# A change to a kernel

A Trainium2 kernel in raw Bass. Each change is traced through the code before it is run; then its result is given, and at the end why.

## The inputs

From the reference program:

~~~python
kernel_name = 'mk_gnn_preln_d1_gnn_r8_38d407'
_drawn_inputs = setup_inputs
def setup_inputs(seed: int=0):
    np.random.seed(seed)
    _w = jnp.asarray
    def _rec_inputs():
        import jax
        import jax.numpy as jnp
        _gk = jax.random.key(seed)
        x = -0.0001006 + 1 * jax.random.normal(jax.random.fold_in(_gk, 1), (6250, 96), jnp.float32)
        _s = jax.random.randint(jax.random.fold_in(_gk, 2), (50000,), 0, 6250, jnp.int32)
        _d = jax.random.randint(jax.random.fold_in(_gk, 3), (50000,), 0, 6250, jnp.int32)
        _loop = jnp.arange(6250, dtype=jnp.int32)
        src = jnp.concatenate([_s, _d, _loop])
        dst = jnp.concatenate([_d, _s, _loop])
        _o = jnp.argsort(dst, stable=True)
        src = src[_o]
        dst = dst[_o]
        edge_attr_96 = 5.93493e-05 + 1.00006 * jax.random.normal(jax.random.fold_in(_gk, 11), (106250, 96), jnp.float32)
        return (x, src, dst, edge_attr_96)
    x, src, dst, edge_attr_96 = _rec_inputs()
    def _L0_gnn_setup():
        import jax, jax.numpy as jnp
        import numpy as np
        N_NODES = 6250
        N_EDGES = 100000
        NIN = 96
        NOUT = 96
        key = jax.random.key(seed)
        ks = jax.random.split(key, 10)
        s = 1.0 / np.sqrt(NIN)
        so = 1.0 / np.sqrt(NOUT)
        return {'x': jax.random.normal(ks[0], (N_NODES, NIN), dtype=jnp.float32), 'edge_index': jax.random.randint(ks[1], (2, N_EDGES), 0, N_NODES, dtype=jnp.int64), 'edge_attr': jax.random.normal(ks[2], (N_EDGES, NIN), dtype=jnp.float32), 'W_edge': jax.random.uniform(ks[3], (NIN, NIN), jnp.float32, -s, s), 'b_edge': jax.random.uniform(ks[4], (NIN,), jnp.float32, -s, s), 'eps': jnp.zeros((), dtype=jnp.float32), 'W1': jax.random.uniform(ks[5], (NOUT, NIN), jnp.float32, -s, s), 'b1': jax.random.uniform(ks[6], (NOUT,), jnp.float32, -s, s), 'W2': jax.random.uniform(ks[7], (NOUT, NOUT), jnp.float32, -so, so), 'b2': jax.random.uniform(ks[8], (NOUT,), jnp.float32, -so, so)}
    _L0_gnn_all = _L0_gnn_setup()
    _L0_gnn_in = {k: v for k, v in _L0_gnn_all.items() if k in ('W_edge', 'b_edge', 'eps', 'W1', 'b1', 'W2', 'b2')}
    del _L0_gnn_all
    return {'x': x, 'src': src, 'dst': dst, 'edge_attr_96': edge_attr_96, 'L0_gnn_W_edge': _L0_gnn_in['W_edge'], 'L0_gnn_b_edge': _L0_gnn_in['b_edge'], 'L0_gnn_eps': _L0_gnn_in['eps'], 'L0_gnn_W1': _L0_gnn_in['W1'], 'L0_gnn_b1': _L0_gnn_in['b1'], 'L0_gnn_W2': _L0_gnn_in['W2'], 'L0_gnn_b2': _L0_gnn_in['b2']}
def setup_inputs(seed=0):
    import zlib
    import numpy as np
    out = dict(_drawn_inputs(seed))
    spreads = {}
    factors = {'L0_gnn_b1': 6.168}
    for name, (base, spread) in spreads.items():
        noise = np.random.default_rng([zlib.crc32(name.encode()), seed]).standard_normal(out[name].shape)
        drawn = base * np.exp(spread * noise) if base else spread * noise
        out[name] = jnp.asarray(drawn.astype(out[name].dtype))
    for name, factor in factors.items():
        out[name] = (out[name] * factor).astype(out[name].dtype)
    return out
~~~

## The kernel

This version passes the check below.

~~~python
from contextlib import ExitStack
import numpy as np
import concourse.bass as bass
from concourse import mybir
ALU = mybir.AluOpType
ACT = mybir.ActivationFunctionType
F32 = mybir.dt.float32
I32 = mybir.dt.int32
AX = mybir.AxisListType
EDGE_TILE = 128
SIDE_TILES = 10
SIDES = 2
HALF_TILES = 5
WINDOW = 128
BANK = 512
LN_EPS = 1e-5
LAST_SIDES = (8, 7)
SLOTS = 2
NODE_PARTS = 125
NODE_RUN = 5
LN_COLS = 10
LN_SPLIT = 20
BASE_COLS = 4
FIRST_BURST = 8
BOUND_ROWS = 96
Z_SPLIT = 320
def engine_spread(parts):
    whole = parts - parts % 16
    return [(0, whole)] + ([(whole, parts)] if whole < parts else [])
def batch_plan(tiles):
    rest = tiles - SIDES * sum(LAST_SIDES)
    assert rest % (SIDES * SIDE_TILES) == 0
    return [SIDE_TILES] * (rest // (SIDES * SIDE_TILES)) + list(LAST_SIDES)
def gnn_layer(nc, x, edge_t, src_tiles, dst_tiles, dst_rows, w_edge_t, b_edge,
              eps, w1_t, b1, w2_t, b2, out):
    N, D = x.shape
    E = edge_t.shape[1]
    TILES, TAIL = E // EDGE_TILE, E % EDGE_TILE
    plan = batch_plan(TILES)
    BATCHES = len(plan)
    LAST = BATCHES - 1
    side = plan
    tiles_of = [SIDES * m for m in side]
    MOST = max(tiles_of)
    first_tile = [sum(tiles_of[:c]) for c in range(BATCHES)]
    halves = [[(s, t, min(t + HALF_TILES, n)) for s in range(SIDES) for t in range(0, n, HALF_TILES)] for n in side]
    adds_to = [sum(len(h) for h in halves[:c]) for c in range(BATCHES + 1)]
    half_at = [{(s, t0): i for i, (s, t0, _) in enumerate(h)} for h in halves]
    gathers_to = [{(s, t0): sum(t1 - u0 for k in range(c % SLOTS, c + 1, SLOTS) for (u, u0, t1) in halves[k]
                                if (u, u0) == (s, t0)) for (s, t0, _) in halves[c]} for c in range(BATCHES)]
    NP, RUN = NODE_PARTS, NODE_RUN
    BLOCK = NP * RUN
    BLOCKS = N // BLOCK
    COLS = N // NP
    base_steps = [(j, min(j + BASE_COLS, COLS)) for j in range(0, COLS, BASE_COLS)]
    BASES = len(base_steps)
    LN_CHUNKS = COLS // LN_COLS
    z_parts = [(0, Z_SPLIT), (Z_SPLIT, BLOCK)]
    assert sum(tiles_of) == TILES
    assert N == BLOCKS * BLOCK and COLS % LN_COLS == 0 and SIDES * BATCHES <= BOUND_ROWS
    assert 0 < TAIL and HALF_TILES * D <= BANK and (RUN - 1) * D + WINDOW <= BANK and BASE_COLS * NP <= BANK
    spread = engine_spread(NP)
    h_table = nc.dram_tensor("h_table", (N, D), F32, kind="Internal").ap()
    with ExitStack() as ctx:
        def sb(name, shape, dt=F32):
            return ctx.enter_context(nc.sbuf_tensor(name, shape, dt))
        def psum(name, shape, dt=F32):
            return ctx.enter_context(nc.psum_tensor(name, shape, dt))
        def sem(name):
            return ctx.enter_context(nc.semaphore(name))
        x_all = sb("x_all", [NP, COLS * D])
        h_all = sb("h_all", [NP, COLS * D])
        hidden = sb("hidden", [D + 1, N])
        stats = sb("stats", [NP, COLS, 6])
        raw_stats = sb("raw_stats", [128, SIDES * SIDE_TILES, 6])
        LN_ALL = COLS + SIDES * SIDE_TILES
        mean2 = sb("mean2", [128, LN_ALL])
        gap = sb("gap", [128, LN_ALL])
        spread2 = sb("spread2", [128, LN_ALL])
        std = sb("std", [128, LN_ALL])
        rstd = sb("rstd", [128, LN_ALL])
        shift = sb("shift", [128, LN_ALL])
        eps_col = sb("eps_col", [128, 1])
        acc = sb("acc", [D, N + WINDOW])
        scale_eps = sb("scale_eps", [D, 1])
        scale_one_eps = sb("scale_one_eps", [D, 1])
        w_edge = sb("w_edge", [D + 1, D])
        w1 = sb("w1", [D, D])
        b1_col = sb("b1_col", [D, 1])
        w2 = sb("w2", [D + 1, WINDOW])
        ident = sb("ident", [128, 128])
        iota_sb = sb("iota_sb", [128, WINDOW])
        first_last = sb("first_last", [BOUND_ROWS, 2])
        bounds_f = sb("bounds_f", [128, 2 * BOUND_ROWS])
        span_f = sb("span_f", [1, 3 * BOUND_ROWS // 2])
        bounds_i = sb("bounds_i", [1, 5 * BOUND_ROWS // 2], I32)
        src_all = sb("src_all", [128, TILES + 1], I32)
        dst_all = sb("dst_all", [128, TILES + 1], I32)
        dst_rel = sb("dst_rel", [128, TILES + 4])
        edge_in = [sb(f"edge_in{b}", [D + 1, MOST * EDGE_TILE]) for b in range(SLOTS)]
        gathered = [sb(f"gathered{b}", [128, SIDES * SIDE_TILES * D]) for b in range(SLOTS)]
        msg = [sb(f"msg{b}", [128, MOST * D]) for b in range(2)]
        select = sb("select", [128, MOST, WINDOW])
        edge_tail_in = sb("edge_tail_in", [D + 1, TAIL])
        tail_gathered = sb("tail_gathered", [TAIL, D])
        msg_tail = sb("msg_tail", [TAIL, D])
        dst_by_row = sb("dst_by_row", [BOUND_ROWS, dst_rows.shape[1]], I32)
        edge_ps = [[psum(f"edge_ps{s}{i}", [128, BANK]) for i in range(2)] for s in range(SIDES)]
        prep_ps = [psum(f"prep_ps{s}", [128, BANK]) for s in range(2)]
        agg_ps = psum("agg_ps", [128, BANK])
        const_ps = psum("const_ps", [128, BANK])
        src_first_in = sem("src_first_in")
        src_rest_in = sem("src_rest_in")
        x_in = [sem(f"x_in{c}") for c in range(LN_CHUNKS)]
        dst_in = sem("dst_in")
        dst_rows_in = sem("dst_rows_in")
        weights_in = sem("weights_in")
        ident_made = sem("ident_made")
        iota_made = sem("iota_made")
        consts_copied = sem("consts_copied")
        ones_set = sem("ones_set")
        hidden_ones_set = sem("hidden_ones_set")
        dve_step = sem("dve_step")
        var_ready = sem("var_ready")
        std_done = sem("std_done")
        norm_ready = sem("norm_ready")
        h_done = sem("h_done")
        table_stored = sem("table_stored")
        raw_var_ready = sem("raw_var_ready")
        raw_std_done = sem("raw_std_done")
        raw_norm_ready = sem("raw_norm_ready")
        raw_h_done = sem("raw_h_done")
        bounds_min_max = sem("bounds_min_max")
        bounds_spread = sem("bounds_spread")
        bounds_ready = sem("bounds_ready")
        h_turned = sem("h_turned")
        base_put = sem("base_put")
        x_again_in = sem("x_again_in")
        edges_in = [sem(f"edges_in{b}") for b in range(SLOTS)]
        gather_in = [[[sem(f"gather_in{b}{s}{i}") for i in range(2)] for s in range(SIDES)] for b in range(SLOTS)]
        tail_in = sem("tail_in")
        tail_gather_in = sem("tail_gather_in")
        tail_edge_done = sem("tail_edge_done")
        tail_added = sem("tail_added")
        tail_relu_done = sem("tail_relu_done")
        edge_done = sem("edge_done")
        added = sem("added")
        relu_done = sem("relu_done")
        select_made = sem("select_made")
        agg_done = sem("agg_done")
        side_summed = sem("side_summed")
        acc_summed = sem("acc_summed")
        offsets_made = sem("offsets_made")
        acc_final = sem("acc_final")
        z_done = sem("z_done")
        mlp_relu_done = sem("mlp_relu_done")
        mlp2_done = sem("mlp2_done")
        result_done = sem("result_done")
        stored = sem("stored")
        x_dram = x.rearrange("(p j) d -> p (j d)", p=NP)
        table_dram = h_table.rearrange("(p j) d -> p (j d)", p=NP)
        x_by_block = x.rearrange("(w p i) d -> p w (i d)", p=NP, i=RUN)
        out_dram = out.rearrange("(w p i) d -> p w (i d)", p=NP, i=RUN)
        x_blocks = h_all[:].rearrange("p (w c) -> p w c", w=BLOCKS)
        hidden_nodes = hidden[:].rearrange("f (w p i) -> f w i p", p=NP, i=RUN)
        acc_nodes = acc[:, 0:N].rearrange("f (p j) -> f j p", p=NP)
        iota_ps = const_ps[:, 0:WINDOW]
        base_banks = [agg_ps, prep_ps[0], prep_ps[1]]
        tail_ps = prep_ps[0][:, 0:D]
        bounds_ps = prep_ps[1][:, 0:2 * BOUND_ROWS]
        z_banks = [[agg_ps, prep_ps[0]], [prep_ps[1], const_ps]]
        def chunk_of(c):
            return slice(c * LN_COLS * D, (c + 1) * LN_COLS * D)
        def edges_of(c):
            return edge_t[:, first_tile[c] * EDGE_TILE:(first_tile[c] + tiles_of[c]) * EDGE_TILE]
        N_WEIGHTS = 7
        block = ctx.enter_context(nc.Block())
        @block.sync
        def _(sp):
            sp.dma_start(src_all[:, 0:tiles_of[0]], src_tiles[:, 0:tiles_of[0]]).then_inc(src_first_in, 16)
            for c in range(LN_CHUNKS):
                for a, b in spread:
                    sp.dma_start(x_all[a:b, chunk_of(c)], x_dram[a:b, chunk_of(c)]).then_inc(x_in[c], 16)
            sp.dma_start(src_all[:, tiles_of[0]:TILES + 1], src_tiles[:, tiles_of[0]:TILES + 1]).then_inc(src_rest_in, 16)
            sp.dma_start(dst_all[:], dst_tiles).then_inc(dst_in, 16)
            for c in range(SLOTS):
                sp.dma_start(edge_in[c][0:D, 0:tiles_of[c] * EDGE_TILE], edges_of(c)).then_inc(edges_in[c], 16)
            for c in range(LN_CHUNKS):
                sp.wait_ge(h_done, c + 1)
                for a, b in spread:
                    sp.dma_start(table_dram[a:b, chunk_of(c)], h_all[a:b, chunk_of(c)]).then_inc(table_stored, 16)
            for c in range(SLOTS, BATCHES):
                sp.wait_ge(edge_done, c - SLOTS + 1)
                n = tiles_of[c] * EDGE_TILE
                sp.dma_start(edge_in[c % SLOTS][0:D, 0:n], edges_of(c)).then_inc(edges_in[c % SLOTS], 16)
            sp.wait_ge(table_stored, 16 * len(spread) * LN_CHUNKS)
            sp.wait_ge(base_put, BASES)
            for a, b in spread:
                sp.dma_start(x_blocks[a:b, :, :], x_by_block[a:b, :, :]).then_inc(x_again_in, 16)
            for c in range(BLOCKS):
                sp.wait_ge(result_done, c + 1)
                for a, b in spread:
                    sp.dma_start(out_dram[a:b, c, :], x_blocks[a:b, c, :]).then_inc(stored, 16)
            sp.wait_ge(stored, 16 * BLOCKS * len(spread))
        @block.gpsimd
        def _(pool):
            nc.gpsimd.memset(ident[:], 0.0).then_inc(ident_made, 1)
            pool.wait_ge(ident_made, 1)
            nc.gpsimd.affine_select(out=ident[:], in_=ident[:], compare_op=ALU.not_equal, fill=1.0, base=0,
                                    pattern=[[-1, 128]], channel_multiplier=1).then_inc(ident_made, 1)
            nc.gpsimd.iota(iota_sb[:], [[1, WINDOW]], base=0, channel_multiplier=0,
                           allow_small_or_imprecise_dtypes=True).then_inc(iota_made, 1)
            def gather(table, c, s, t):
                at = (s * SIDE_TILES + t) * D
                tile = first_tile[c] + s * side[c] + t
                nc.gpsimd.indirect_dma_start(
                    out=gathered[c % SLOTS][:, at:at + D], out_offset=None, in_=table,
                    in_offset=bass.IndirectOffsetOnAxis(ap=src_all[:, tile:tile + 1], axis=0),
                ).then_inc(gather_in[c % SLOTS][s][t // HALF_TILES], 16)
            pool.wait_ge(src_first_in, 16)
            first = [(s, t) for s in range(SIDES) for t in range(side[0])]
            for s, t in first[:FIRST_BURST]:
                gather(x, 0, s, t)
            pool.wait_ge(norm_ready, 2)
            for s, t in first[FIRST_BURST:]:
                gather(x, 0, s, t)
            pool.wait_ge(src_rest_in, 16)
            pool.wait_ge(table_stored, 16 * len(spread) * LN_CHUNKS)
            nc.gpsimd.indirect_dma_start(
                out=tail_gathered[:], out_offset=None, in_=h_table,
                in_offset=bass.IndirectOffsetOnAxis(ap=src_all[0:TAIL, TILES:TILES + 1], axis=0),
            ).then_inc(tail_gather_in, 16)
            for c in range(1, BATCHES):
                for s, t0, t1 in halves[c]:
                    if c >= SLOTS:
                        pool.wait_ge(added, adds_to[c - SLOTS] + half_at[c - SLOTS][(s, t0)] + 1)
                    for t in range(t0, t1):
                        gather(h_table, c, s, t)
        @block.scalar
        def _(act):
            act.dma_start(w_edge[0:D, :], w_edge_t).then_inc(weights_in, 16)
            act.dma_start(w_edge[D:D + 1, :], b_edge.rearrange("(a d) -> a d", a=1)).then_inc(weights_in, 16)
            act.dma_start(scale_eps[:], eps.rearrange("(a b) -> a b", a=1).broadcast_to((D, 1))).then_inc(weights_in, 16)
            act.dma_start(dst_by_row[:], dst_rows).then_inc(dst_rows_in, 16)
            act.dma_start(w1[:], w1_t).then_inc(weights_in, 16)
            act.dma_start(b1_col[:], b1.rearrange("(d a) -> d a", a=1)).then_inc(weights_in, 16)
            act.dma_start(w2[0:D, 0:D], w2_t).then_inc(weights_in, 16)
            act.dma_start(w2[D:D + 1, 0:D], b2.rearrange("(a d) -> a d", a=1)).then_inc(weights_in, 16)
            act.dma_start(edge_tail_in[0:D, :], edge_t[:, TILES * EDGE_TILE:E]).then_inc(tail_in, 16)
            act.wait_ge(iota_made, 1)
            nc.scalar.copy(iota_ps, iota_sb[:]).then_inc(consts_copied, 1)
            def norm(k, c0, c1):
                cols = slice(c0 * LN_COLS, c1 * LN_COLS)
                act.wait_ge(var_ready, k + 1)
                nc.scalar.activation(std[0:NP, cols], spread2[0:NP, cols], ACT.Sqrt, bias=eps_col[0:NP, :],
                                     scale=1.0 / D).then_inc(std_done, 1)
                act.wait_ge(norm_ready, k + 1)
                for c in range(c0, c1):
                    for col in range(c * LN_COLS, (c + 1) * LN_COLS):
                        at = slice(col * D, (col + 1) * D)
                        last = nc.scalar.activation(h_all[:, at], x_all[:, at], ACT.Relu,
                                                    bias=shift[0:NP, col:col + 1], scale=rstd[0:NP, col:col + 1])
                    last.then_inc(h_done, 1)
            norm(0, 0, LN_SPLIT // LN_COLS)
            norm(1, LN_SPLIT // LN_COLS, LN_CHUNKS)
            act.wait_ge(raw_var_ready, 1)
            nc.scalar.activation(std[:, COLS:LN_ALL], spread2[:, COLS:LN_ALL], ACT.Sqrt,
                                 bias=eps_col[:], scale=1.0 / D).then_inc(raw_std_done, 1)
            act.wait_ge(raw_norm_ready, 1)
            for k in range(SIDES * SIDE_TILES):
                tile = gathered[0][:, k * D:(k + 1) * D]
                col = slice(COLS + k, COLS + k + 1)
                last = nc.scalar.activation(tile, tile, ACT.Relu, bias=shift[:, col], scale=rstd[:, col])
            last.then_inc(raw_h_done, 1)
            for c in range(BATCHES):
                for i, (s, t0, t1) in enumerate(halves[c]):
                    act.wait_ge(added, adds_to[c] + i + 1)
                    part = msg[c % 2][:, (s * side[c] + t0) * D:(s * side[c] + t1) * D]
                    nc.scalar.activation(part, part, ACT.Relu).then_inc(relu_done, 1)
                if c == 1:
                    act.wait_ge(tail_added, 1)
                    nc.scalar.activation(msg_tail[:], msg_tail[:], ACT.Relu).then_inc(tail_relu_done, 1)
            act.wait_ge(hidden_ones_set, 1)
            for c in range(BLOCKS):
                for i, (n0, n1) in enumerate(z_parts):
                    act.wait_ge(z_done, len(z_parts) * c + i + 1)
                    nc.scalar.activation(hidden[0:D, c * BLOCK + n0:c * BLOCK + n1], z_banks[c % 2][i][0:D, 0:n1 - n0],
                                         ACT.Relu, bias=b1_col[:, 0:1]).then_inc(mlp_relu_done, 1)
        @block.tensor
        def _(pe):
            def edge_features(c):
                pe.wait_ge(edges_in[c % SLOTS], 16 * (c // SLOTS + 1))
                for i, (s, t0, t1) in enumerate(halves[c]):
                    if c >= 1:
                        before = half_at[c - 1][(s, t0)]
                        pe.wait_ge(added, adds_to[c - 1] + before + 1)
                    for t in range(t0, t1):
                        tile = s * side[c] + t
                        mm = pe.matmul(edge_ps[s][t0 // HALF_TILES][:, (t - t0) * D:(t - t0 + 1) * D],
                                       edge_in[c % SLOTS][:, tile * EDGE_TILE:(tile + 1) * EDGE_TILE], w_edge[:],
                                       start=True, stop=True)
                mm.then_inc(edge_done, 1)
            pe.wait_ge(ident_made, 2)
            for k, (j0, j1) in enumerate(base_steps):
                pe.wait_ge(h_done, (j1 - 1) // LN_COLS + 1)
                if k >= len(base_banks):
                    pe.wait_ge(base_put, k - len(base_banks) + 1)
                for j in range(j0, j1):
                    mm = pe.transpose(base_banks[k % len(base_banks)][0:D, (j - j0) * NP:(j - j0 + 1) * NP],
                                      h_all[:, j * D:(j + 1) * D], ident[0:NP, 0:NP])
                mm.then_inc(h_turned, 1)
            pe.wait_ge(base_put, BASES)
            pe.wait_ge(bounds_min_max, 2)
            for k in range(2):
                mm = pe.matmul(bounds_ps[:, k * BOUND_ROWS:(k + 1) * BOUND_ROWS],
                               first_last[:, k:k + 1].broadcast_to((BOUND_ROWS, 128)),
                               ident[0:BOUND_ROWS, 0:BOUND_ROWS], start=True, stop=True)
            mm.then_inc(bounds_spread, 1)
            pe.wait_ge(weights_in, 16 * N_WEIGHTS)
            pe.wait_ge(ones_set, 1)
            pe.wait_ge(tail_in, 16)
            pe.matmul(tail_ps[0:TAIL, :], edge_tail_in[:], w_edge[:], start=True, stop=True).then_inc(tail_edge_done, 1)
            edge_features(0)
            window = pe.alloc_register("pe_window")
            pe.reg_mov(window, 1)
            def sum_windows(c):
                if c == 0:
                    pe.wait_ge(bounds_ready, 2)
                span = pe.value_load(bounds_i[0:1, 2 * BOUND_ROWS + c:2 * BOUND_ROWS + c + 1], min_val=0, max_val=N - 1)
                pe.wait_ge(relu_done, adds_to[c + 1])
                if c == LAST:
                    pe.wait_ge(tail_relu_done, 1)
                with pe.Fori(0, span + 1, WINDOW):
                    this_window = pe.snap(window)
                    pe.wait_ge(select_made, this_window)
                    pe.wait_ge(acc_summed, this_window)
                    for s in range(SIDES):
                        tail = c == LAST and s == SIDES - 1
                        for t in range(side[c]):
                            tile = s * side[c] + t
                            mm = pe.matmul(agg_ps[0:D, s * WINDOW:(s + 1) * WINDOW], msg[c % 2][:, tile * D:(tile + 1) * D],
                                           select[:, tile, :], start=(t == 0), stop=(t == side[c] - 1 and not tail))
                        if tail:
                            mm = pe.matmul(agg_ps[0:D, s * WINDOW:(s + 1) * WINDOW], msg_tail[:],
                                           select[0:TAIL, tiles_of[c], :], start=False, stop=True)
                    mm.then_inc(agg_done, 1)
                    pe.reg_add(window, window, 1)
            for c in range(BATCHES):
                if c >= 1:
                    sum_windows(c - 1)
                if c + 1 < BATCHES:
                    if c == 0:
                        pe.wait_ge(ones_set, 2)
                    edge_features(c + 1)
            sum_windows(LAST)
            def hidden_sums(c):
                if c >= 2:
                    pe.wait_ge(mlp_relu_done, len(z_parts) * (c - 1))
                for i, (n0, n1) in enumerate(z_parts):
                    pe.matmul(z_banks[c % 2][i][0:D, 0:n1 - n0], w1[:], acc[:, c * BLOCK + n0:c * BLOCK + n1],
                              start=True, stop=True).then_inc(z_done, 1)
            pe.wait_ge(acc_final, 1)
            hidden_sums(0)
            for c in range(BLOCKS):
                if c + 1 < BLOCKS:
                    hidden_sums(c + 1)
                pe.wait_ge(mlp_relu_done, len(z_parts) * (c + 1))
                if c >= 4:
                    pe.wait_ge(result_done, c - 3)
                for i in range(RUN):
                    mm = pe.matmul(edge_ps[c % 2][c // 2 % 2][0:NP, i * D:i * D + WINDOW], hidden_nodes[:, c, i, :],
                                   w2[:], start=True, stop=True)
                mm.then_inc(mlp2_done, 1)
        @block.vector
        def _(dve):
            steps = [0]
            def ordered(instruction):
                steps[0] += 1
                instruction.then_inc(dve_step, 1)
                dve.wait_ge(dve_step, steps[0])
            nc.vector.memset(eps_col[:], LN_EPS)
            nc.vector.memset(w2[:, D:WINDOW], 0.0)
            nc.vector.memset(dst_rel[:, TILES + 1:TILES + 4], 0.0)
            nc.vector.memset(acc[:, N:N + WINDOW], 0.0).then_inc(acc_summed, 1)
            nc.vector.memset(edge_in[0][D:D + 1, :], 1.0)
            nc.vector.memset(edge_tail_in[D:D + 1, :], 1.0).then_inc(ones_set, 1)
            def combine(of, at, count, parts):
                cols = slice(at, at + count)
                nc.vector.tensor_tensor(gap[0:parts, cols], of[:, :, 1], of[:, :, 4], ALU.subtract)
                nc.vector.tensor_tensor(spread2[0:parts, cols], of[:, :, 2], of[:, :, 5], ALU.add)
                ordered(nc.vector.tensor_tensor(mean2[0:parts, cols], of[:, :, 1], of[:, :, 4], ALU.add))
                ordered(nc.vector.tensor_tensor(gap[0:parts, cols], gap[0:parts, cols], gap[0:parts, cols], ALU.mult))
                return nc.vector.scalar_tensor_tensor(spread2[0:parts, cols], gap[0:parts, cols], D / 4.0,
                                                      spread2[0:parts, cols], ALU.mult, ALU.add)
            def scale_and_shift(at, count, parts):
                cols = slice(at, at + count)
                ordered(nc.vector.reciprocal(rstd[0:parts, cols], std[0:parts, cols]))
                return nc.vector.scalar_tensor_tensor(shift[0:parts, cols], mean2[0:parts, cols], -0.5,
                                                      rstd[0:parts, cols], ALU.mult, ALU.mult)
            def chunk_stats(c):
                dve.wait_ge(x_in[c], 16 * len(spread))
                for col in range(c * LN_COLS, (c + 1) * LN_COLS):
                    last = nc.vector.bn_stats(stats[:, col, :], x_all[:, col * D:(col + 1) * D])
                return last
            chunk_stats(0)
            ordered(chunk_stats(1))
            combine(stats[:, 0:LN_SPLIT, :], 0, LN_SPLIT, NP).then_inc(var_ready, 1)
            chunk_stats(2)
            dve.wait_ge(std_done, 1)
            scale_and_shift(0, LN_SPLIT, NP).then_inc(norm_ready, 1)
            chunk_stats(3)
            ordered(chunk_stats(4))
            combine(stats[:, LN_SPLIT:COLS, :], LN_SPLIT, COLS - LN_SPLIT, NP).then_inc(var_ready, 1)
            dve.wait_ge(std_done, 2)
            scale_and_shift(LN_SPLIT, COLS - LN_SPLIT, NP).then_inc(norm_ready, 1)
            dve.wait_ge(dst_rows_in, 16)
            nc.vector.tensor_reduce(first_last[:, 0:1], dst_by_row[:], AX.X, ALU.min).then_inc(bounds_min_max, 1)
            nc.vector.tensor_reduce(first_last[:, 1:2], dst_by_row[:], AX.X, ALU.max).then_inc(bounds_min_max, 1)
            dve.wait_ge(weights_in, 16 * N_WEIGHTS)
            ordered(nc.vector.tensor_scalar(scale_one_eps[:], scale_eps[:], 1.0, None, ALU.add))
            nc.vector.memset(edge_in[1][D:D + 1, :], 1.0).then_inc(ones_set, 1)
            for k, (j0, j1) in enumerate(base_steps):
                n = (j1 - j0) * NP
                dve.wait_ge(h_turned, k + 1)
                nc.vector.tensor_scalar(acc_nodes[:, j0:j1, :],
                                        base_banks[k % len(base_banks)][0:D, 0:n].rearrange("f (j p) -> f j p", p=NP),
                                        scale_one_eps[:, 0:1], None, ALU.mult).then_inc(base_put, 1)
            dve.wait_ge(bounds_spread, 1)
            ordered(nc.vector.tensor_copy(bounds_f[:], bounds_ps))
            nc.vector.tensor_copy(bounds_i[:, 0:2 * BOUND_ROWS], bounds_ps[0:1, :]).then_inc(bounds_ready, 1)
            ordered(nc.vector.tensor_tensor(span_f[:, 0:BOUND_ROWS], bounds_f[0:1, BOUND_ROWS:2 * BOUND_ROWS],
                                            bounds_f[0:1, 0:BOUND_ROWS], ALU.subtract))
            pairs = span_f[:, 0:BOUND_ROWS].rearrange("p (c s) -> p c s", s=SIDES)
            ordered(nc.vector.tensor_reduce(span_f[:, BOUND_ROWS:BOUND_ROWS + BOUND_ROWS // 2], pairs, AX.X, ALU.max))
            nc.vector.tensor_copy(bounds_i[:, 2 * BOUND_ROWS:2 * BOUND_ROWS + BOUND_ROWS // 2],
                                  span_f[:, BOUND_ROWS:BOUND_ROWS + BOUND_ROWS // 2]).then_inc(bounds_ready, 1)
            dve.wait_ge(dst_in, 16)
            changes = [c for c in range(BATCHES) if c == 0 or side[c] != side[c - 1]] + [BATCHES]
            for c0, c1 in zip(changes, changes[1:]):
                n, sides = side[c0], (c1 - c0) * SIDES
                cols = slice(first_tile[c0], first_tile[c0] + sides * n)
                nc.vector.tensor_tensor(
                    dst_rel[:, cols].rearrange("p (g t) -> p g t", t=n),
                    dst_all[:, cols].rearrange("p (g t) -> p g t", t=n),
                    bounds_f[:, c0 * SIDES:c1 * SIDES].unsqueeze(2).broadcast_to((128, sides, n)), ALU.subtract)
            last_side = SIDES * BATCHES - 1
            nc.vector.tensor_scalar(dst_rel[:, TILES:TILES + 1], dst_all[:, TILES:TILES + 1],
                                    bounds_f[:, last_side:last_side + 1], None, ALU.subtract).then_inc(offsets_made, 1)
            def make_select(at, tiles):
                nc.vector.tensor_tensor(
                    select[:, 0:tiles, :],
                    iota_ps.unsqueeze(1).broadcast_to((128, tiles, WINDOW)),
                    dst_rel[:, bass.ds(at, tiles)].unsqueeze(2).broadcast_to((128, tiles, WINDOW)),
                    ALU.is_equal).then_inc(select_made, 1)
            for s, t0, t1 in halves[0]:
                dve.wait_ge(gather_in[0][s][t0 // HALF_TILES], 16 * gathers_to[0][(s, t0)])
                for k in range(s * SIDE_TILES + t0, s * SIDE_TILES + t1):
                    last = nc.vector.bn_stats(raw_stats[:, k, :], gathered[0][:, k * D:(k + 1) * D])
            ordered(last)
            combine(raw_stats[:], COLS, SIDES * SIDE_TILES, 128).then_inc(raw_var_ready, 1)
            dve.wait_ge(raw_std_done, 1)
            scale_and_shift(COLS, SIDES * SIDE_TILES, 128).then_inc(raw_norm_ready, 1)
            dve.wait_ge(consts_copied, 1)
            dve.wait_ge(offsets_made, 1)
            make_select(0, tiles_of[0])
            dve.wait_ge(raw_h_done, 1)
            window = dve.alloc_register("dve_window")
            dve.reg_mov(window, 1)
            over = dve.alloc_register("dve_over")
            below = dve.alloc_register("dve_below")
            node = [dve.alloc_register(f"dve_node{s}") for s in range(SIDES)]
            def add_sums(s, first, at):
                dve.reg_mov(node[s], first + at - N)
                dve.reg_alu(below, node[s], 31, ALU.logical_shift_right)
                dve.reg_mul(node[s], node[s], below)
                dve.reg_add(node[s], node[s], N)
                cols = bass.ds(dve.snap(node[s], min_val=0, max_val=N), WINDOW)
                return nc.vector.tensor_tensor(acc[:, cols], acc[:, cols], agg_ps[0:D, s * WINDOW:(s + 1) * WINDOW],
                                               ALU.add)
            def sum_windows(c):
                firsts = [dve.value_load(bounds_i[0:1, SIDES * c + s:SIDES * c + s + 1], min_val=0, max_val=N - 1)
                          for s in range(SIDES)]
                span = dve.value_load(bounds_i[0:1, 2 * BOUND_ROWS + c:2 * BOUND_ROWS + c + 1], min_val=0, max_val=N - 1)
                at = first_tile[c]
                tiles = tiles_of[c] + (c == LAST)
                step = 0 if c == LAST else tiles
                widest = tiles if c == LAST else max(tiles, tiles_of[c + 1] + (c + 1 == LAST))
                with dve.Fori(0, span + 1, WINDOW) as done:
                    this_window = dve.snap(window)
                    dve.wait_ge(agg_done, this_window)
                    nc.vector.tensor_scalar(dst_rel[:, at:at + tiles], dst_rel[:, at:at + tiles], float(-WINDOW), None,
                                            ALU.add).then_inc(offsets_made, 1)
                    dve.wait_ge(acc_summed, this_window)
                    add_sums(0, firsts[0], done).then_inc(side_summed, 1)
                    dve.reg_mov(over, span - done - WINDOW)
                    dve.reg_alu(over, over, 31, ALU.logical_shift_right)
                    dve.reg_mul(over, over, step)
                    dve.reg_add(over, over, at)
                    dve.wait_ge(offsets_made, this_window + 1)
                    make_select(dve.snap(over, min_val=at, max_val=at + step), widest)
                    dve.wait_ge(side_summed, this_window)
                    add_sums(1, firsts[1], done).then_inc(acc_summed, 1)
                    dve.reg_add(window, window, 1)
            for c in range(BATCHES):
                slot = c % SLOTS
                dve.wait_ge(edge_done, c + 1)
                for s, t0, t1 in halves[c]:
                    i = t0 // HALF_TILES
                    dve.wait_ge(gather_in[slot][s][i], 16 * gathers_to[c][(s, t0)])
                    at, to = s * side[c] + t0, s * SIDE_TILES + t0
                    n = (t1 - t0) * D
                    nc.vector.tensor_tensor(msg[c % 2][:, at * D:at * D + n], edge_ps[s][i][:, 0:n],
                                            gathered[slot][:, to * D:to * D + n], ALU.add).then_inc(added, 1)
                if c == 1:
                    dve.wait_ge(tail_edge_done, 1)
                    dve.wait_ge(tail_gather_in, 16)
                    nc.vector.tensor_tensor(msg_tail[:], tail_ps[0:TAIL, :], tail_gathered[:],
                                            ALU.add).then_inc(tail_added, 1)
                if c == 1:
                    dve.wait_ge(base_put, BASES)
                if c >= 1:
                    sum_windows(c - 1)
                if c == LAST - 1:
                    nc.vector.memset(hidden[D:D + 1, :], 1.0).then_inc(hidden_ones_set, 1)
            sum_windows(LAST)
            dve.wait_ge(acc_summed, dve.snap(window))
            nc.vector.memset(eps_col[:], 0.0).then_inc(acc_final, 1)
            dve.wait_ge(x_again_in, 16 * len(spread))
            for c in range(BLOCKS):
                dve.wait_ge(mlp2_done, c + 1)
                nc.vector.tensor_tensor(x_blocks[:, c, :], x_blocks[:, c, :], edge_ps[c % 2][c // 2 % 2][0:NP, 0:RUN * D],
                                        ALU.add).then_inc(result_done, 1)
def kernel(x, src, dst, edge_attr_96, L0_gnn_W_edge, L0_gnn_b_edge, L0_gnn_eps, L0_gnn_W1, L0_gnn_b1, L0_gnn_W2,
           L0_gnn_b2):
    import concourse.bacc as bacc
    from concourse.bass_utils import run_bass_kernel_spmd
    x, src, dst, edge = (np.asarray(a) for a in (x, src, dst, edge_attr_96))
    E, D = edge.shape
    plan = batch_plan(E // EDGE_TILE)
    ends = np.cumsum([n for n in plan for _ in range(SIDES)])
    def by_tile(index):
        tiles = -(-E // EDGE_TILE)
        return np.pad(index, (0, tiles * EDGE_TILE - E)).reshape(tiles, EDGE_TILE).T
    def by_side(index):
        rows = [np.resize(part, SIDE_TILES * EDGE_TILE) for part in np.split(index, ends[:-1] * EDGE_TILE)]
        return np.stack(rows + rows[-1:] * (BOUND_ROWS - len(rows)))
    laid_out = {
        "x": x,
        "edge_t": edge.T,
        "src_tiles": by_tile(src),
        "dst_tiles": by_tile(dst),
        "dst_rows": by_side(dst),
        "w_edge_t": np.asarray(L0_gnn_W_edge).T,
        "b_edge": np.asarray(L0_gnn_b_edge),
        "eps": np.asarray(L0_gnn_eps).reshape(1),
        "w1_t": np.asarray(L0_gnn_W1).T,
        "b1": np.asarray(L0_gnn_b1),
        "w2_t": np.asarray(L0_gnn_W2).T,
        "b2": np.asarray(L0_gnn_b2),
    }
    nc = bacc.Bacc("TRN2", target_bir_lowering=False, num_devices=1)
    arrays, args = {}, {}
    for name, a in laid_out.items():
        a = np.ascontiguousarray(a)
        arrays[f"{name}_dram"] = a
        args[name] = nc.dram_tensor(f"{name}_dram", a.shape, mybir.dt.from_np(a.dtype), kind="ExternalInput").ap()
    out = nc.dram_tensor("out_dram", x.shape, F32, kind="ExternalOutput").ap()
    gnn_layer(nc, out=out, **args)
    result = run_bass_kernel_spmd(nc, [arrays], core_ids=[0])
    return result.results[0]["out_dram"]
~~~

## The check

Each version is built for the chip and then run in the instruction-level simulator with its race detector on. The run must end, and the outputs must be finite and agree with the reference within bounds. A version can fail by a data race, a semaphore race, a deadlock, NaN or inf, wrong values, a read of memory that it has not written, or a refusal by the build. The simulator fills memory that was never written with NaN and refuses most reads of bytes that still belong to an earlier tile.

## Change 1, to the kernel above

~~~diff
--- before.py
+++ after.py
@@ -236,6 +236,7 @@
                         pool.wait_ge(added, adds_to[c - SLOTS] + half_at[c - SLOTS][(s, t0)] + 1)
                     for t in range(t0, t1):
                         gather(h_table, c, s, t)
+                    pool.wait_ge(gather_in[c % SLOTS][s][t0 // HALF_TILES], 16 * (gathers_to[c][(s, t0)] - 1))
         @block.scalar
         def _(act):
             act.dma_start(w_edge[0:D, :], w_edge_t).then_inc(weights_in, 16)
~~~

### Trace

1. The diff has one hunk, in the gpsimd block. After the `for t in range(t0, t1)` loop that issues one half's gathers, it adds `pool.wait_ge(gather_in[c % SLOTS][s][t0 // HALF_TILES], 16 * (gathers_to[c][(s, t0)] - 1))`. It touches the eight `gather_in` semaphores. No buffer, bank, shape or increment changes.

2. Shapes: E = 106250, so TILES = 830 and TAIL = 10. The plan is (830 - 30)/20 = 40 batches with side 10, then 8 and 7, giving BATCHES = 42 and LAST = 41. The loop with the new line runs c = 1..41. Halves are (0,5) and (5,10) per side, then (5,8) at c = 40 and (5,7) at c = 41. Every key `(s, t0)` exists in `gathers_to[c]`, and `t0 // HALF_TILES` is 0 or 1, so indexing is legal.

3. Can the wait be unreachable? At c = 1, s = 0, t0 = 0, slot 1: `gathers_to` is 5, the target is 64, and five gathers adding 16 each have already been issued. The sum reaches 80. At c = 2, slot 0 had five from batch 0, so the total is 10 and the target is 144 of 160. At c = 40, half (5,8), the total is 20·5 + 3 = 103 and the target is 1632 of 1648. At c = 41, half (5,7), it is 102 and 1616 of 1632. All targets lie below what the issued DMAs deliver, so the wait always ends.

4. Could Pool's stall close a cycle with another engine? The gathers waited on depend only on their own descriptors. Later gathers wait for `added`, which DVE raises after the full count of an earlier batch and after `edge_done`. Neither depends on a gather Pool has yet to issue for a later batch. No cycle forms.

5. Which increments meet the target? Take c = 1, half (0,5). `gather` ends with `.then_inc(gather_in[c % SLOTS][s][t // HALF_TILES], 16)` for t = 0..4, all on the same semaphore. Pool issues the five back to back with no wait between them, then waits for 64. Is it necessarily the first four that give 64? The Trainium skill's "DMA: Bandwidth & Descriptors" says that engines finish independently, that completion is not in issue order across DMAs, and that two in-flight DMAs sharing a semaphore can fill each other's counts. Gather 4 can therefore contribute some or all of its 16 while gather 0 is still short. The wait at 64 can be met by several different sets of increments.

6. Does an order exist from elsewhere? Between gathers 0 and 4 Pool has only the issue loop. The slot's earlier contents are settled: at c = 3 the base 80 is complete, because `pool.wait_ge(added, ...)` follows DVE's wait for 80. That fixes the base but not the new five. For c = 3 the target 144 = 80 + 64 is ambiguous in the same manner. The last trip, c = 41 half (5,7), has base 1600 and two in flight; 1616 may come from either one or a mixture.

7. How do the existing waits compare? DVE's `dve.wait_ge(gather_in[slot][s][i], 16 * gathers_to[c][(s, t0)])` asks for the full total, and further increments on that slot are held by `added`. `edges_in` has one DMA per value, gated by `edge_done`. `x_in`, `weights_in`, `table_stored`, `x_again_in` and `stored` are awaited at their full counts. No printed wait stops at a partial count of several in-flight DMAs; the new one is the first.

8. Does data go wrong from it? After the new wait Pool only issues later gathers. Their targets are a different half or a slot guarded by `added`, and `src_all` is not rewritten. DVE still waits for the full 80, 160 and so on before reading `gathered`. Values and memory accesses stay ordered, so no data race, NaN or stale read follows.

9. Is the operand legal? A wait with a Python integer on gpsimd has the same form as its neighbours, and the smallest target is 64. The build has no printed reason to refuse.

10. Weighing: deadlock, memory race and wrong values are closed by steps 3, 4 and 8. What remains is certain on the first trip, c = 1: a wait for 64 with 80 in flight from five unordered DMAs. Different increments can meet it, which is the semaphore race that the detector looks for, even though no data rests on it. The forecast is a semaphore race at this wait. The residual doubt is whether the detector ignores a wait that protects nothing, or treats this one queue as ordered.

Verdict before the run: it fails with a semaphore race (chance of passing: 13 in 100).

### Result

The version failed with a semaphore race.

~~~text
SemaphoreRace: Pool (I-289) waits for semaphore $137 gather_in100 >= 64, which can be met by Pool (I-274) (incremented it to 16), Pool (I-277) (incremented it to 32), Pool (I-280) (incremented it to 48), Pool (I-283) (incremented it to 64) and also by Pool (I-277) (incremented it to 32), Pool (I-280) (incremented it to 48), Pool (I-283) (incremented it to 64), Pool (I-286) (incremented it to 80): on hardware the wait may pass after either.
~~~

## Trying a fix

Steps 5 and 10 found it: Pool's I-289 is the added wait at c = 1, half (0, 5), asking `gather_in100` for 64. The gathers I-274 to I-283 meet it, and so do I-277 to I-286. The last gather must be issued after the wait.

~~~diff
--- before.py
+++ after.py
@@ -236,6 +236,7 @@
                         pool.wait_ge(added, adds_to[c - SLOTS] + half_at[c - SLOTS][(s, t0)] + 1)
                     for t in range(t0, t1):
+                        if t == t1 - 1:
+                            pool.wait_ge(gather_in[c % SLOTS][s][t0 // HALF_TILES], 16 * (gathers_to[c][(s, t0)] - 1))
                         gather(h_table, c, s, t)
-                    pool.wait_ge(gather_in[c % SLOTS][s][t0 // HALF_TILES], 16 * (gathers_to[c][(s, t0)] - 1))
         @block.scalar
         def _(act):
~~~

At each wait the issued gathers sum exactly to the target: 64 at c = 1, 144 at c = 2, 1616 at c = 41. The last gather follows in Pool's order, so one still stays in flight past the half, as the change intended. Every half has at least two tiles, and the awaited gathers need nothing later, so no deadlock should arise. DVE's full-count waits are unchanged. A small doubt remains over a hidden second fault. Chance of passing: 95 in 100.

The patched version passed the check.

The pass confirms that waiting for `16 * (gathers_to[c][(s, t0)] - 1)` before the last gather cures the race; the patched version was not run on a chip. The last gather no longer overlaps the earlier ones of its half, but may still be in flight when Pool goes on to the next half. "The last gather must be issued after the wait" is too strong: a wait for the full total after it would also remove the ambiguity.

## Why change 1 failed

The deciding rule is that a wait must not be reachable by different sets of increments. The message states it, and the Trainium skill's "DMA: Bandwidth & Descriptors" gives the physical ground. Before the change, DVE's full-count wait and `added` protected these lines, and they still do. On a chip, passing the added wait early would have changed issue timing only (not run).

The trace in hindsight. Step 5 decided it, and step 6 rightly found no order from elsewhere. The result settles the doubt in step 10: the detector does not excuse a wait that protects nothing, nor does it take the increments of these gathers as ordered because they share the Pool queue. Step 8, that no data depends on the wait, rests on printed lines and agrees with the message naming no memory access. The patched version keeps the wait's value and moves its place: an increment ordered after a wait does not race with it.

To carry over. When a change adds a wait on a semaphore shared by several DMAs in flight, check every increment that its value does not count: each must be ordered after the wait, or after the increments that the wait counts. A total less one DMA races when that DMA is ordered after neither, even if no data relies on the wait.
